# A change to a kernel

A Trainium2 kernel in raw Bass. Each change is traced through the code before it is run; then its result is given, and at the end why.

## The inputs

From the reference program:

~~~python
kernel_name = 'mk_xattn_ffn_d1_seqx_r4_8e2e26'
~~~

The reference program's inputs, by name, type and shape:

~~~text
x: float32 [4, 512, 256]
ctx_768: float32 [4, 512, 192]
L0_xattn_Wq: float32 [256, 256]
L0_xattn_bq: float32 [256]
L0_xattn_Wk: float32 [192, 256]
L0_xattn_bk: float32 [256]
L0_xattn_Wv: float32 [192, 256]
L0_xattn_bv: float32 [256]
L0_ffn_Wr: float32 [8, 256]
L0_ffn_W1: float32 [8, 1024, 256]
L0_ffn_b1: float32 [8, 1024]
L0_ffn_W2: float32 [8, 256, 1024]
L0_ffn_b2: float32 [8, 256]
~~~

## The kernel

This version passes the check below. Parts that the changes do not touch are left out, as marked.

~~~python
import math
from contextlib import ExitStack
import concourse.bass as bass
from concourse import mybir
F32 = mybir.dt.float32
F16 = mybir.dt.float16
BF16 = mybir.dt.bfloat16
I32 = mybir.dt.int32
ALU = mybir.AluOpType
ACT = mybir.ActivationFunctionType
AX = mybir.AxisListType
P = 128
B, LQ, D = 4, 512, 256
LK, TXT = 512, 192
E, M = 8, 1024
EPS = 1e-5
LEAST = -3e38
SCALE = float(D) ** -0.5
QT = LQ // P
KT = LK // P
NT = B * QT
DC = D // P
MC = M // P
TXT2 = TXT - P
N = NT * P
META = 4
ROW = D + META
TR = 2 * P
REGION = TR + N
UNITS = 2 * E
RING = 3
QUARTERS = 4
MQ = MC // QUARTERS
EARLY = -(-(2 * (B - 1) * LQ - E * (TR - 1)) // TR)
BLOCKS = (2 * N - EARLY * TR + E * (P - 1)) // P
SINGLES = E - 1
PAIRS = (BLOCKS - SINGLES) // 2
LATE = PAIRS + SINGLES
SLOTS = EARLY + LATE
SEG = 2 * E
XB = 2
MB = 4
def expert_tiles():
    pairs = [(s,) for s in range(EARLY + PAIRS)]
    singles = list(range(EARLY + PAIRS, SLOTS))
    return pairs + [tuple(singles[k:k + 2]) for k in range(0, SINGLES, 2)]
TILES = expert_tiles()
NTILES = len(TILES)
def is_pair(t):
    return TILES[t][0] < EARLY + PAIRS
def halves(t):
    return 2 if is_pair(t) else len(TILES[t])
BEFORE = [sum(halves(k) for k in range(t)) for t in range(NTILES + 1)]
def projection_order():
    def steps(name, b, count):
        return [(name, b, k) for k in range(count)]
    order = steps("k", 0, DC) + steps("v", 0, KT) + steps("xt", 0, DC) + steps("q", 0, DC)
    for b in range(B):
        u = QT * b
        if b:
            order += steps("sum", u - 1, 1) + steps("x2t", b - 1, DC) + steps("logits", b - 1, 1)
        order += steps("sum", u, 1)
        if b + 1 < B:
            order += steps("k", b + 1, DC) + steps("sum", u + 1, 1) + steps("xt", b + 1, DC)
            order += steps("v", b + 1, KT) + steps("sum", u + 2, 1) + steps("q", b + 1, DC)
        if b:
            order += steps("rank", b - 1, 1)
    order += steps("sum", UNITS - 3, 1) + steps("sum", UNITS - 2, 1) + steps("sum", UNITS - 1, 1)
    order += steps("x2t", B - 1, DC) + steps("logits", B - 1, 1) + steps("rank", B - 1, 1)
    return {use: n for n, use in enumerate(order)}
def taken_by_vector(use, n):
    return use[0] == "rank" or (use[0] in ("v", "q") and n % 2 == 1)
def build(nc, x, ctxT, Wq, bq, Wk, bk, Wv, bv, WrT, W1T, b1, W2T, b2, rows, out):
    uses = projection_order()
    with ExitStack() as ctx:
        def psum(name, shape, dt=F32):
            return ctx.enter_context(nc.psum_tensor(name, shape, dt))
        def sem(name):
            return ctx.enter_context(nc.semaphore(name))
        def sb(name, shape, dt=F32, scope=ctx):
            return scope.enter_context(nc.sbuf_tensor(name, shape, dt))
        w1h = sb("w1h", [P, E, DC * M], F16)
        w1l = sb("w1l", [P, E, DC * M], F16)
        w2h = sb("w2h", [P, E, MC * D], F16)
        w2l = sb("w2l", [P, E, MC * D], F16)
        ident = sb("ident", [P, P])
        before = sb("before", [P, P], BF16)
# ... lines 88 to 93 left out
        lane = sb("lane", [P, 2])
        spare = sb("spare", [P, 2], I32)
        b1_sb = sb("b1_sb", [P, E, MC])
# ... lines 97 to 108 left out
        up = sb("up", [P, UNITS, 2], I32)
        down = sb("down", [P, UNITS, 2], I32)
# ... lines 111 to 114 left out
        expert_of = sb("expert_of", [P, SLOTS], I32)
        row_of = sb("row_of", [P, SLOTS], I32)
        rank_of = sb("rank_of", [P, SLOTS])
        again = sb("again", [P, SLOTS])
        have, whole, units, pairs = (sb(name, [P, E], I32) for name in ("have", "whole", "units", "pairs"))
# ... lines 120 to 149 left out
        xm = sb("xm", [P, MB, 2, META])
        gates = sb("gates", [P, 4, 2])
        attn = ExitStack()
        def sa(name, shape, dt=F32):
            return sb(name, shape, dt, attn)
# ... lines 155 to 178 left out
        gh = sm("gh", [P, 2, MC, TR], F16)
        gl = sm("gl", [P, 2, MC, TR], F16)
        xT = sm("xT", [P, XB, 2 * DC, TR], F16)
# ... lines 182 to 189 left out
        h_ps = [s_ps[0], s_ps[1], t_ps[0], t_ps[1]]
        y_ps = o_ps
# ... lines 192 to 235 left out
        tables_ready = sem("tables_ready")
# ... lines 237 to 239 left out
        xt_in = [sem(f"xt_in{i}") for i in range(XB)]
        meta_in = [sem(f"meta_in{i}") for i in range(MB)]
        h_full = sem("h_full")
        g_ready = sem("g_ready")
        gs_ready = sem("gs_ready")
        y_full = sem("y_full")
        y_ready = sem("y_ready")
        g_high = sem("g_high")
        y_biased = sem("y_biased")
        gated = sem("gated")
# ... lines 250 to 252 left out
        def unit_tiles(u):
            e = u // 2
            return (w1h[:, e, :], w1l[:, e, :]) if u % 2 == 0 else (w2h[:, e, :], w2l[:, e, :])
        def rows_in(t):
            return 16 * sum(len(TILES[k]) for k in range(t % XB, t + 1, XB))
        def metas_in(t):
            return 16 * sum(len(TILES[k]) for k in range(t % MB, t + 1, MB))
        block = ctx.enter_context(nc.Block())
        @block.sync
        def _(sp):
            def load_unit(u):
                if u >= RING:
                    sp.wait_ge(low_ready, u - RING + 1)
                src = W1T[u // 2] if u % 2 == 0 else W2T[u // 2]
                c = DC if u % 2 == 0 else MC
                sp.dma_start(staged[:, u % RING, :].rearrange("p (c n) -> p c n", c=c),
                             src.rearrange("(c p) n -> p c n", p=P)).then_inc(staged_in[u % RING], 16)
            def load_ctx(b):
                if b:
                    sp.wait_ge(proj_full, uses["v", b - 1, KT - 1] + 1)
                sp.dma_start(ctx_sb[:, 0, :], ctxT[b, 0:P, :]).then_inc(ctx_in, 16)
                sp.dma_start(ctx_sb[0:TXT2, 1, :], ctxT[b, P:TXT, :]).then_inc(ctx_in, 16)
            sp.dma_start(wk_sb[:, 0, :], Wk[0:P, :]).then_inc(wk_in, 16)
            sp.dma_start(wk_sb[0:TXT2, 1, :], Wk[P:TXT, :]).then_inc(wk_in, 16)
            load_ctx(0)
            sp.dma_start(x_sb[:, 0, :, :], x[0].rearrange("(t p) d -> p t d", p=P)).then_inc(x_in[0], 16)
            sp.dma_start(wv_sb[:, 0, :], Wv[0:P, :]).then_inc(w_in, 16)
            sp.dma_start(wv_sb[0:TXT2, 1, :], Wv[P:TXT, :]).then_inc(w_in, 16)
            sp.dma_start(wq_sb[:], Wq.rearrange("(c p) n -> p c n", p=P)).then_inc(w_in, 16)
            sp.dma_start(x_sb[:, 1, :, :], x[1].rearrange("(t p) d -> p t d", p=P)).then_inc(x_in[1], 16)
            sp.dma_start(wr_sb[:], WrT.rearrange("(c p) n -> p c n", p=P)).then_inc(wr_in, 16)
            for u in range(RING):
                load_unit(u)
            load_ctx(1)
            for u in range(RING, UNITS):
                if u % QT == 1 and u // QT + 1 < B:
                    load_ctx(u // QT + 1)
                load_unit(u)
            def load_rows(t):
                if t >= XB:
                    sp.wait_ge(h_full, QUARTERS * (t - XB + 1))
                if t >= MB:
                    sp.wait_ge(added, 16 * BEFORE[t - MB + 1])
                wide = TR if is_pair(t) else P
                for r, slot in enumerate(TILES[t]):
                    first = sp.value_load(row_of[0:1, slot:slot + 1], min_val=0, max_val=E * REGION - wide)
                    sp.dma_start_transpose(xT[:, t % XB, :, r * P:r * P + wide],
                                           rows[bass.ds(first, wide), 0:D].bitcast(F16)).then_inc(xt_in[t % XB], 16)
                    sp.dma_start(xm[:, t % MB, r:r + wide // P, :],
                                 rows[bass.ds(first, wide), D:ROW].rearrange("(h p) d -> p h d", p=P)).then_inc(meta_in[t % MB], 16)
            sp.wait_ge(tables_ready, 1)
            sp.wait_ge(pads_set, 16 * E)
            sp.wait_ge(sent[0], 16 * QT * 4)
            sp.wait_ge(sent[1], 16 * QT * 2)
            load_rows(0)
            load_rows(1)
            sp.wait_ge(low_ready, UNITS)
            sp.dma_start(b2_sb[:], b2.partition_broadcast(P)).then_inc(b2_in, 16)
            for t in range(2, EARLY):
                load_rows(t)
            sp.wait_ge(tables_ready, 2)
            for i in range(2):
                sp.wait_ge(sent[i], 16 * QT * 4)
            for t in range(EARLY, NTILES):
                load_rows(t)
            sp.wait_ge(spare_set, 16)
            sp.wait_ge(stored, 16 * B)
            sp.wait_ge(added, 16 * BEFORE[NTILES])
        @block.gpsimd
        def _(pool):
# ... lines 323 to 381 left out
            def second_over_first(b):
                pool.wait_ge(gap_ready, b + 1)
                nc.gpsimd.tensor_tensor(ratio[:], euler[:], gap[:], ALU.pow).then_inc(ratio_ready, 1)
            def send_rows(b, k):
                pool.wait_ge(gate_ready, b + 1)
                pool.wait_ge(row_split, 2 * (b + 1))
                for q in range(QT):
                    pool.indirect_dma_start(out=rows, out_offset=bass.IndirectOffsetOnAxis(ap=place[:, b, k, q:q + 1], axis=0),
                                            in_=send[b % 2][:, q, :], in_offset=None).then_inc(sent[b % 2], 16)
            rsqrt(0, 0, ln_var, ln_rstd)
            add_bv(0)
# ... lines 393 to 410 left out
            def scatter(t):
                for r in range(halves(t)):
                    pool.wait_ge(y_ready, BEFORE[t] + r + 1)
                    if r == 0 or not is_pair(t):
                        pool.wait_ge(added, 16 * (BEFORE[t] + r))
                    pool.indirect_dma_start(out=out, out_offset=bass.IndirectOffsetOnAxis(
                                                ap=xm[:, t % MB, r, META - 1:META].bitcast(I32), axis=0),
                                            in_=y2[:, t % 2, r, :], in_offset=None, compute_op=ALU.add).then_inc(added, 16)
            pool.wait_ge(stored, 16 * (B - 1))
            pool.wait_ge(spare_set, 16)
            scatter(0)
            second_over_first(B - 1)
            scatter(1)
            send_rows(B - 1, 0)
            send_rows(B - 1, 1)
            for t in range(2, EARLY):
                scatter(t)
            pool.wait_ge(stored, 16 * B)
            for t in range(EARLY, NTILES):
                scatter(t)
        @block.tensor
        def _(pe):
            pe.wait_ge(wk_in, 32)
            def begin(use):
                n = uses[use]
                if n >= 2:
                    pe.wait_ge(proj_free[n % 2], n // 2)
                return proj[n % 2]
            def taken(use):
                pe.wait_ge(proj_free[uses[use] % 2], uses[use] // 2 + 1)
            part = [P, TXT2]
            def keys(b):
                pe.wait_ge(ctx_in, 32 * (b + 1))
                for c in range(DC):
                    bank = begin(("k", b, c))
# ... lines 446 to 502 left out
            def turn_normal(b):
                pe.wait_ge(xn2_ready, b + 1)
                turn_rows("x2t", b, xn2)
            def logits(b):
                bank = begin(("logits", b, 0))
                taken(("x2t", b, 0))
                taken(("x2t", b, 1))
                for q in range(QT):
                    for c in range(DC):
                        i = nc.tensor.matmul(bank[:, q * E:(q + 1) * E], normT[:, c, q * P:(q + 1) * P],
                                             wr_sb[:, c, :], start=(c == 0), stop=(c == DC - 1))
                i.then_inc(proj_full, 1)
            def ranks(b):
                bank = begin(("rank", b, 0))
                pe.wait_ge(chosen_ready, b + 1)
                m = chosen[:].rearrange("p q e -> p (q e)")
                n = QT * E
                nc.tensor.matmul(bank[:, 0:n], before[:], m, start=True, stop=False, skip_group_check=True)
                for k in range(1, QT):
                    nc.tensor.matmul(bank[:, k * E:n], ones[:], m[:, 0:n - k * E], start=False, stop=False,
                                     skip_group_check=True)
                for k in range(QT):
                    i = nc.tensor.matmul(bank[:, n:n + E], ones[:], m[:, k * E:(k + 1) * E], start=False,
                                         stop=(k == QT - 1), skip_group_check=True)
                i.then_inc(proj_full, 1)
            def add_all(u):
                pe.wait_ge(squared, u + 1)
                bank = begin(("sum", u, 0))
                nc.tensor.matmul(bank[:, 0:2], ones32[:], sq[:, u, :], start=True, stop=True).then_inc(proj_full, 1)
# ... lines 532 to 573 left out
            add_all(UNITS - 3)
            add_all(UNITS - 2)
            add_all(UNITS - 1)
            def hidden(t, experts):
                pe.wait_ge(xt_in[t % XB], rows_in(t))
                wide = TR if is_pair(t) else P
                for m in range(MC):
                    if t and m % MQ == 0:
                        pe.wait_ge(g_ready, (t - 1) * QUARTERS + (m // MQ + 1))
                    for r, e in enumerate(experts):
                        k = 0
                        for w, x_at in ((w1h, 0), (w1h, DC), (w1l, 0)):
                            for c in range(DC):
                                at = c * M + m * P
                                to = (m % MQ) * TR + r * P
                                i = nc.tensor.matmul(h_ps[m // MQ][:, to:to + wide],
                                                     w[:, bass.ds(e, 1), at:at + P].rearrange("p a n -> p (a n)"),
                                                     xT[:, t % XB, x_at + c, r * P:r * P + wide],
                                                     start=(k == 0), stop=(k == 3 * DC - 1))
                                k += 1
                    if m % MQ == MQ - 1:
                        i.then_inc(h_full, 1)
            def second(t, experts):
                for chunks in (range(0, MC - MQ), range(MC - MQ, MC)):
                    for r in range(halves(t)):
                        e = experts[0] if is_pair(t) else experts[r]
                        if chunks[0] == 0 and t:
                            pe.wait_ge(y_ready, BEFORE[t - 1] + r + 1)
                        for m in chunks:
                            if r == 0 and m % MQ == 0:
                                pe.wait_ge(gs_ready, t * QUARTERS + (m // MQ + 1))
                            parts = ((gh, w2h), (gh, w2l), (gl, w2h))
                            for k, (l, w) in enumerate(parts):
                                i = nc.tensor.matmul(y_ps[r][:, 0:D], l[:, t % 2, m, r * P:(r + 1) * P],
                                                     w[:, bass.ds(e, 1), m * D:(m + 1) * D].rearrange("p a n -> p (a n)"),
                                                     start=(m == 0 and k == 0), stop=(m == MC - 1 and k == 2))
                        if chunks[-1] == MC - 1:
                            i.then_inc(y_full, 1)
            def experts_of(t):
                return [pe.value_load(expert_of[0:1, s:s + 1], min_val=0, max_val=E - 1) for s in TILES[t]]
            pe.wait_ge(tables_ready, 1)
            now = experts_of(0)
            pe.wait_ge(low_ready, UNITS)
            hidden(0, now)
            turn_normal(B - 1)
            logits(B - 1)
            for t in range(NTILES):
                then = None
                if t + 1 < NTILES:
                    if t + 1 == EARLY:
                        pe.wait_ge(tables_ready, 2)
                    then = experts_of(t + 1)
                    hidden(t + 1, then)
                if t == 0:
                    ranks(B - 1)
                second(t, now)
                now = then
        @block.scalar
        def _(act):
            act.dma_start(bk_sb[:], bk).then_inc(bk_in, 16)
            act.dma_start(bq_sb[:], bq).then_inc(b_in, 16)
            act.dma_start(b1_sb[:], b1).then_inc(b_in, 16)
            act.dma_start(bv_sb[:], bv.partition_broadcast(P)).then_inc(b_in, 16)
            act.wait_ge(bk_in, 16)
            def take(use, out_ap, in_ap, bias=None, scale=1.0):
                n = uses[use]
                if taken_by_vector(use, n):
                    return
                act.wait_ge(proj_full, n + 1)
                if bias is None:
                    nc.scalar.activation(out_ap, in_ap, ACT.Copy, scale=scale).then_inc(proj_free[n % 2], 1)
                else:
                    nc.scalar.activation(out_ap, in_ap, ACT.Identity, bias=bias, scale=scale).then_inc(proj_free[n % 2], 1)
            def soft(b, q):
                n = QT * b + q
                act.wait_ge(max_ready, n + 1)
                if n >= 2:
                    act.wait_ge(t_full, n - 1)
                nc.scalar.activation(probs[:, n % 2, :], s_ps[n % 2][:, 0:LK], ACT.Exp, bias=negmax[:, n:n + 1],
                                     accum_out=rowsum[:, n:n + 1]).then_inc(p_ready, 1)
# ... lines 654 to 739 left out
            high(UNITS - 1)
            nc.scalar.activation(warm[:, 1:2], warm[:, 0:1], ACT.Gelu).then_inc(warmed, 1)
            act.wait_ge(warmed, 1)
            act.wait_ge(tables_ready, 1)
            def gelus(t):
                experts = [act.value_load(expert_of[0:1, s:s + 1], min_val=0, max_val=E - 1) for s in TILES[t]]
                wide = TR if is_pair(t) else P
                for s in range(QUARTERS):
                    act.wait_ge(h_full, t * QUARTERS + (s + 1))
                    if t:
                        act.wait_ge(gs_ready, (t - 1) * QUARTERS + (s + 1))
                    for m in range(s * MQ, (s + 1) * MQ):
                        for r, e in enumerate(experts):
                            at = (m % MQ) * TR + r * P
                            i = nc.scalar.activation(g[:, m, r * P:r * P + wide], h_ps[s][:, at:at + wide], ACT.Gelu,
                                                     bias=b1_sb[:, bass.ds(e, 1), m:m + 1].rearrange("p a n -> p (a n)"),
                                                     scale=down[:, bass.ds(e * 2, 1), 0:1].rearrange("p a n -> p (a n)").bitcast(F32))
                    i.then_inc(g_ready, 1)
            for t in range(NTILES):
                if t == EARLY:
                    act.wait_ge(tables_ready, 2)
                gelus(t)
                if t == 0:
# ... lines 763 to 765 left out
        def _(dve):
            links = [0]
            def link(ins):
                links[0] += 1
                ins.then_inc(chain, 1)
                dve.wait_ge(chain, links[0])
            def set_out():
                dve.wait_ge(b_in, 48)
                dve.wait_ge(consts, 1)
                nc.vector.tensor_scalar(bqs_sb[:], bq_sb[:], SCALE, None, ALU.mult).then_inc(bqs_ready, 1)
                link(nc.vector.tensor_tensor(b1q[:], b1_sb[:], b1_sb[:], ALU.mult))
                link(nc.vector.tensor_scalar(b1q[:], b1q[:], 4.0, None, ALU.mult))
# ... lines 778 to 812 left out
            def ln2_apply(b):
                dve.wait_ge(ln2_rstd, b + 1)
                if b:
                    dve.wait_ge(proj_full, uses["x2t", b - 1, 1] + 1)
                    dve.wait_ge(row_split, 2 * b)
                for q in range(QT):
                    i = normal(1, b, q, xn2[:, q, :], x_sb[:, b % 2, q, :])
                i.then_inc(xn2_ready, 1)
# ... lines 821 to 857 left out
            def route_logits(b):
                n = uses["logits", b, 0]
                dve.wait_ge(proj_free[n % 2], n // 2 + 1)
                link(nc.vector.tensor_reduce(top[:], lg[:], AX.X, ALU.max))
                link(nc.vector.tensor_tensor(less_top[:], lg[:], wide(top[:]), ALU.subtract))
            def route_first(b):
                link(nc.vector.scalar_tensor_tensor(out=first_at[:], in0=less_top[:], scalar=0.0, in1=rank8[:],
                                                    op0=ALU.is_equal, op1=ALU.mult))
                link(nc.vector.tensor_reduce(first8[:], first_at[:], AX.X, ALU.max))
                link(nc.vector.tensor_tensor(first_one[:], rank8[:], wide(first8[:]), ALU.is_equal))
            def route_second(b):
                link(nc.vector.scalar_tensor_tensor(out=others[:], in0=first_one[:], scalar=LEAST,
                                                    in1=less_top[:], op0=ALU.mult, op1=ALU.add))
                nc.vector.tensor_reduce(gap[:], others[:], AX.X, ALU.max).then_inc(gap_ready, 1)
                dve.wait_ge(gap_ready, b + 1)
                link(nc.vector.tensor_tensor(second_at[:], others[:], wide(gap[:]), ALU.is_equal))
                link(nc.vector.tensor_tensor(second_at[:], second_at[:], rank8[:], ALU.mult))
                link(nc.vector.tensor_reduce(second8[:], second_at[:], AX.X, ALU.max))
                link(nc.vector.tensor_tensor(second_one[:], rank8[:], wide(second8[:]), ALU.is_equal))
                nc.vector.tensor_tensor(chosen[:], first_one[:], second_one[:], ALU.add).then_inc(chosen_ready, 1)
            def route_gates(b):
                if b >= 2:
                    dve.wait_ge(sent[b % 2], 32 * QT * (b // 2))
                if b == 0:
                    dve.wait_ge(pads_set, 16 * E)
                    dve.wait_ge(spare_set, 16)
                to = send[b % 2][:, :, D:ROW]
                nc.vector.tensor_copy(to[:, :, 2], first8[:])
                nc.vector.tensor_copy(to[:, :, 3].bitcast(I32), token[:, QT * b:QT * (b + 1)])
                dve.wait_ge(ratio_ready, b + 1)
                link(nc.vector.tensor_scalar(exp_sum[:], ratio[:], 1.0, None, ALU.add))
                link(nc.vector.reciprocal(exp_inv[:], exp_sum[:]))
                nc.vector.tensor_copy(to[:, :, 0], exp_inv[:])
                nc.vector.tensor_tensor(to[:, :, 1], ratio[:], exp_inv[:], ALU.mult)
            def route_places(b):
                n = uses["rank", b, 0]
                bank = proj[n % 2]
                dve.wait_ge(proj_full, n + 1)
                ahead = nextrow[:, b, :].unsqueeze(1).to_broadcast([P, QT, E])
                link(nc.vector.tensor_tensor(next_at[:], bank[:, 0:QT * E].rearrange("p (q e) -> p q e", e=E), ahead, ALU.add))
                nc.vector.tensor_tensor(nextrow[:, b + 1, :], bank[:, QT * E:QT * E + E], nextrow[:, b, :],
                                        ALU.add).then_inc(proj_free[n % 2], 1)
                nc.vector.tensor_tensor(place_of[:, 0], next_at[:], first_one[:], ALU.mult)
                link(nc.vector.tensor_tensor(place_of[:, 1], next_at[:], second_one[:], ALU.mult))
                link(nc.vector.tensor_reduce(place_sum[:], place_of[:], AX.X, ALU.add))
                nc.vector.tensor_copy(place[:, b, :, :], place_sum[:]).then_inc(gate_ready, 1)
# ... lines 904 to 994 left out
            def late_table():
                end = nextrow[:, B, :]
                link(nc.vector.scalar_tensor_tensor(out=have[:], in0=end, scalar=float(P - 1), in1=rest[:],
                                                    op0=ALU.add, op1=ALU.subtract))
                nc.vector.tensor_scalar(units[:], have[:], P.bit_length() - 1, None, ALU.logical_shift_right)
                link(nc.vector.tensor_scalar(pairs[:], have[:], P.bit_length(), None, ALU.logical_shift_right))
                nc.vector.tensor_copy(odd[:], units[:])
                link(nc.vector.tensor_scalar(lens[:, 0:E], pairs[:], 2.0, None, ALU.mult))
                nc.vector.tensor_reduce(pair_sum[:], lens[:, 0:E], AX.X, ALU.add)
                link(nc.vector.tensor_tensor(lens[:, E:SEG], odd[:], lens[:, 0:E], ALU.subtract))
                nc.vector.tensor_scalar(pair_sum[:], pair_sum[:], 0.5, None, ALU.mult)
                link(nc.vector.tensor_tensor_scan(last_seg[:], lens[:], none[:], 0.0, ALU.add, ALU.add))
                link(nc.vector.tensor_tensor(first_seg[:], last_seg[:], lens[:], ALU.subtract))
                link(nc.vector.scalar_tensor_tensor(out=late_pos[:], in0=slot_min[:], scalar=pair_sum[:], in1=slot_add[:],
                                                    op0=ALU.min, op1=ALU.add))
                link(nc.vector.tensor_tensor(late_hot[:], per_slot(late_pos[:], LATE, SEG), per_part(last_seg[:], LATE, SEG), ALU.is_ge))
                nc.vector.tensor_tensor(odd[:], lens[:, 0:E], first_seg[:, E:SEG], ALU.subtract)
                nc.vector.scalar_tensor_tensor(out=seg_row[:, 0:E], in0=first_seg[:, 0:E], scalar=-float(P), in1=rest[:],
                                               op0=ALU.mult, op1=ALU.add)
                link(nc.vector.tensor_reduce(late_seg[:], late_hot[:], AX.X, ALU.add))
                nc.vector.scalar_tensor_tensor(out=seg_row[:, E:SEG], in0=odd[:], scalar=float(P), in1=rest[:],
                                               op0=ALU.mult, op1=ALU.add)
                link(nc.vector.tensor_scalar(late_seg[:], late_seg[:], float(SEG - 1), None, ALU.min))
                nc.vector.tensor_copy(seg_end[:].rearrange("p (k e) -> p k e", k=2), per_part(end, 2, E))
                link(nc.vector.tensor_tensor(late_hot[:], per_slot(late_seg[:], LATE, SEG), per_part(seg_no[:], LATE, SEG), ALU.is_equal))
                nc.vector.tensor_tensor(late_row[:], late_hot[:], per_part(seg_row[:], LATE, SEG), ALU.mult)
                link(nc.vector.tensor_tensor(late_end[:], late_hot[:], per_part(seg_end[:], LATE, SEG), ALU.mult))
                nc.vector.tensor_reduce(late_at[:], late_row[:], AX.X, ALU.add)
                link(nc.vector.tensor_reduce(late_stop[:], late_end[:], AX.X, ALU.add))
                nc.vector.scalar_tensor_tensor(out=late_offset[:], in0=late_pos[:], scalar=float(P), in1=late_at[:],
                                               op0=ALU.mult, op1=ALU.add)
                link(nc.vector.tensor_tensor(late_stop[:], late_stop[:], slot_wide[:], ALU.subtract))
                nc.vector.tensor_scalar(late_back[:], late_seg[:], float(E), -float(E), ALU.is_ge, ALU.mult)
                link(nc.vector.tensor_tensor(late_start[:], late_offset[:], late_stop[:], ALU.min))
                link(nc.vector.tensor_tensor(late_expert[:], late_seg[:], late_back[:], ALU.add))
                nc.vector.tensor_copy(expert_of[:, EARLY:SLOTS], late_expert[:])
                nc.vector.tensor_scalar(rank_of[:, EARLY:SLOTS], late_expert[:], -1.0, float(E), ALU.mult, ALU.add)
                nc.vector.tensor_tensor(again[:, EARLY:SLOTS], late_offset[:], late_start[:], ALU.subtract)
                nc.vector.tensor_copy(row_of[:, EARLY:SLOTS], late_start[:]).then_inc(tables_ready, 1)
            aggregate(1, B - 1, stats2_ready, ln2_var)
            early_table()
# ... lines 1036 to 1042 left out
            for u in range(0, UNITS, 2):
                nc.vector.tensor_tensor(undo[:, u // 2:u // 2 + 1], down[:, u, 1:2].bitcast(F32),
                                        down[:, u + 1, 0:1].bitcast(F32), ALU.mult)
            dve.wait_ge(tables_ready, 1)
            def split(t, s, experts):
                dve.wait_ge(g_ready, t * QUARTERS + (s + 1))
                m = slice(s * MQ, (s + 1) * MQ)
                wide = TR if is_pair(t) else P
                scales = [up[:, bass.ds(e * 2, 1), 1:2].rearrange("p a n -> p (a n)").bitcast(F32) for e in experts]
                for r, by in enumerate(scales):
                    n = slice(r * P, r * P + wide)
                    i = nc.vector.tensor_scalar(gh[:, t % 2, m, n], g[:, m, n], by, None, ALU.mult)
                i.then_inc(g_high, 1)
                dve.wait_ge(g_high, t * QUARTERS + (s + 1))
                for r, by in enumerate(scales):
                    n = slice(r * P, r * P + wide)
                    i = nc.vector.scalar_tensor_tensor(out=gl[:, t % 2, m, n], in0=g[:, m, n], scalar=by, in1=gh[:, t % 2, m, n],
                                                       op0=ALU.mult, op1=ALU.subtract)
                i.then_inc(gs_ready, 1)
            def gate(t):
                dve.wait_ge(meta_in[t % MB], metas_in(t))
                for k, slot in enumerate(TILES[t]):
                    n = slice(0, 2) if is_pair(t) else slice(k, k + 1)
                    rank = rank_of[:, slot:slot + 1]
                    first, second, choice = (xm[:, t % MB, n, c] for c in range(3))
                    nc.vector.scalar_tensor_tensor(out=gates[:, 0, n], in0=choice, scalar=rank, in1=first,
                                                   op0=ALU.is_equal, op1=ALU.mult)
                    link(nc.vector.scalar_tensor_tensor(out=gates[:, 1, n], in0=choice, scalar=rank, in1=second,
                                                        op0=ALU.not_equal, op1=ALU.mult))
                    link(nc.vector.tensor_tensor(gates[:, 2, n], gates[:, 0, n], gates[:, 1, n], ALU.add))
                    i = nc.vector.scalar_tensor_tensor(out=gates[:, 3, n], in0=lane[:, 0:halves(t) if is_pair(t) else 1],
                                                       scalar=again[:, slot:slot + 1], in1=gates[:, 2, n],
                                                       op0=ALU.is_ge, op1=ALU.mult)
                i.then_inc(gated, 1)
            def result(t, r, e):
                dve.wait_ge(y_full, BEFORE[t] + r + 1)
                nc.vector.scalar_tensor_tensor(out=y1[:, r, :], in0=y_ps[r][:, 0:D], scalar=undo[:, bass.ds(e, 1)],
                                               in1=b2_sb[:, bass.ds(e, 1), :].rearrange("p a n -> p (a n)"),
                                               op0=ALU.mult, op1=ALU.add).then_inc(y_biased, 1)
                dve.wait_ge(y_biased, BEFORE[t] + r + 1)
                nc.vector.tensor_scalar(y2[:, t % 2, r, :], y1[:, r, :], gates[:, 3, r:r + 1], None,
                                        ALU.mult).then_inc(y_ready, 1)
            def results(t, experts):
                gate(t)
                if t >= 2:
                    dve.wait_ge(added, 16 * BEFORE[t - 1])
                dve.wait_ge(gated, t + 1)
                for r in range(halves(t)):
                    result(t, r, experts[0] if is_pair(t) else experts[r])
            def splits(t):
                if t == EARLY:
                    dve.wait_ge(tables_ready, 2)
                experts = [dve.value_load(expert_of[0:1, s:s + 1], min_val=0, max_val=E - 1) for s in TILES[t]]
                for s in range(QUARTERS):
                    split(t, s, experts)
                return experts
            ln2_apply(B - 1)
            now = splits(0)
            dve.wait_ge(b2_in, 16)
            route_logits(B - 1)
            route_first(B - 1)
            route_second(B - 1)
            for t in range(NTILES):
                then = splits(t + 1) if t + 1 < NTILES else None
                results(t, now)
                now = then
                if t == 0:
                    route_gates(B - 1)
                    route_places(B - 1)
                if t == 1:
                    late_table()
def kernel(x, ctx_768, L0_xattn_Wq, L0_xattn_bq, L0_xattn_Wk, L0_xattn_bk, L0_xattn_Wv, L0_xattn_bv,
           L0_ffn_Wr, L0_ffn_W1, L0_ffn_b1, L0_ffn_W2, L0_ffn_b2):
    import numpy as np
    from concourse import bacc
    from concourse.bass_utils import run_bass_kernel_spmd
    def lay(a, *axes):
        a = np.asarray(a)
        return np.ascontiguousarray(a.transpose(*axes) if axes else a)
    arrays = {
        "x": lay(x),
        "ctxT": lay(ctx_768, 0, 2, 1),
        "Wq": lay(L0_xattn_Wq),
        "bq": lay(np.asarray(L0_xattn_bq).reshape(DC, P), 1, 0),
        "Wk": lay(L0_xattn_Wk),
        "bk": lay(np.asarray(L0_xattn_bk).reshape(DC, P), 1, 0),
        "Wv": lay(L0_xattn_Wv),
        "bv": lay(L0_xattn_bv),
        "WrT": lay(L0_ffn_Wr, 1, 0),
        "W1T": lay(L0_ffn_W1, 0, 2, 1),
        "b1": lay(np.asarray(L0_ffn_b1).reshape(E, MC, P), 2, 0, 1),
        "W2T": lay(L0_ffn_W2, 0, 2, 1),
        "b2": lay(L0_ffn_b2),
    }
    nc = bacc.Bacc("TRN2", target_bir_lowering=False, num_devices=1)
    args = [nc.dram_tensor(n, a.shape, mybir.dt.from_np(a.dtype), kind="ExternalInput").ap() for n, a in arrays.items()]
    out = nc.dram_tensor("out", (N + TR, D), F32, kind="ExternalOutput").ap()
    rows = nc.dram_tensor("rows", (E * REGION, ROW), F32).ap()
    build(nc, *args, rows, out)
    r = run_bass_kernel_spmd(nc, [arrays], core_ids=[0])
    return r.results[0]["out"][:N].reshape(B, LQ, D)
~~~

## The check

Each version is built for the chip and then run in the instruction-level simulator with its race detector on. The run must end, and the outputs must be finite and agree with the reference within bounds. A version can fail by a data race, a semaphore race, a deadlock, NaN or inf, wrong values, a read of memory that it has not written, or a refusal by the build. The simulator fills memory that was never written with NaN and refuses most reads of bytes that still belong to an earlier tile.

## Change 1, to the kernel above

~~~diff
--- before.py
+++ after.py
@@ -29,8 +29,7 @@
 REGION = TR + N
 UNITS = 2 * E
 RING = 3
-QUARTERS = 4
-MQ = MC // QUARTERS
+MQ = MC // 4
 EARLY = -(-(2 * (B - 1) * LQ - E * (TR - 1)) // TR)
 BLOCKS = (2 * N - EARLY * TR + E * (P - 1)) // P
 SINGLES = E - 1
@@ -41,16 +40,24 @@
 XB = 2
 MB = 4
 def expert_tiles():
-    pairs = [(s,) for s in range(EARLY + PAIRS)]
+    pairs = list(range(EARLY + PAIRS))
     singles = list(range(EARLY + PAIRS, SLOTS))
-    return pairs + [tuple(singles[k:k + 2]) for k in range(0, SINGLES, 2)]
+    alone = EARLY + PAIRS - SINGLES - 1
+    return pairs[:alone] + [s for both in zip(pairs[alone:-1], singles) for s in both] + pairs[-1:]
 TILES = expert_tiles()
 NTILES = len(TILES)
 def is_pair(t):
-    return TILES[t][0] < EARLY + PAIRS
+    return TILES[t] < EARLY + PAIRS
 def halves(t):
-    return 2 if is_pair(t) else len(TILES[t])
+    return 2 if is_pair(t) else 1
+def width(t):
+    return P * halves(t)
+def chunks(t):
+    return MQ * 2 // halves(t)
+def groups(t):
+    return MC // chunks(t)
 BEFORE = [sum(halves(k) for k in range(t)) for t in range(NTILES + 1)]
+GROUPS = [sum(groups(k) for k in range(t)) for t in range(NTILES + 1)]
 def projection_order():
     def steps(name, b, count):
         return [(name, b, k) for k in range(count)]
@@ -254,9 +261,11 @@
             e = u // 2
             return (w1h[:, e, :], w1l[:, e, :]) if u % 2 == 0 else (w2h[:, e, :], w2l[:, e, :])
         def rows_in(t):
-            return 16 * sum(len(TILES[k]) for k in range(t % XB, t + 1, XB))
+            return 16 * (t // XB + 1)
         def metas_in(t):
-            return 16 * sum(len(TILES[k]) for k in range(t % MB, t + 1, MB))
+            return 16 * (t // MB + 1)
+        def split_of(t, m):
+            return GROUPS[t] + m // chunks(t) + 1
         block = ctx.enter_context(nc.Block())
         @block.sync
         def _(sp):
@@ -290,16 +299,15 @@
                 load_unit(u)
             def load_rows(t):
                 if t >= XB:
-                    sp.wait_ge(h_full, QUARTERS * (t - XB + 1))
+                    sp.wait_ge(h_full, GROUPS[t - XB + 1])
                 if t >= MB:
                     sp.wait_ge(added, 16 * BEFORE[t - MB + 1])
-                wide = TR if is_pair(t) else P
-                for r, slot in enumerate(TILES[t]):
-                    first = sp.value_load(row_of[0:1, slot:slot + 1], min_val=0, max_val=E * REGION - wide)
-                    sp.dma_start_transpose(xT[:, t % XB, :, r * P:r * P + wide],
-                                           rows[bass.ds(first, wide), 0:D].bitcast(F16)).then_inc(xt_in[t % XB], 16)
-                    sp.dma_start(xm[:, t % MB, r:r + wide // P, :],
-                                 rows[bass.ds(first, wide), D:ROW].rearrange("(h p) d -> p h d", p=P)).then_inc(meta_in[t % MB], 16)
+                slot, wide = TILES[t], width(t)
+                first = sp.value_load(row_of[0:1, slot:slot + 1], min_val=0, max_val=E * REGION - wide)
+                sp.dma_start_transpose(xT[:, t % XB, :, 0:wide],
+                                       rows[bass.ds(first, wide), 0:D].bitcast(F16)).then_inc(xt_in[t % XB], 16)
+                sp.dma_start(xm[:, t % MB, 0:halves(t), :],
+                             rows[bass.ds(first, wide), D:ROW].rearrange("(h p) d -> p h d", p=P)).then_inc(meta_in[t % MB], 16)
             sp.wait_ge(tables_ready, 1)
             sp.wait_ge(pads_set, 16 * E)
             sp.wait_ge(sent[0], 16 * QT * 4)
@@ -411,19 +419,18 @@
             def scatter(t):
                 for r in range(halves(t)):
                     pool.wait_ge(y_ready, BEFORE[t] + r + 1)
-                    if r == 0 or not is_pair(t):
+                    if r == 0:
                         pool.wait_ge(added, 16 * (BEFORE[t] + r))
                     pool.indirect_dma_start(out=out, out_offset=bass.IndirectOffsetOnAxis(
                                                 ap=xm[:, t % MB, r, META - 1:META].bitcast(I32), axis=0),
                                             in_=y2[:, t % 2, r, :], in_offset=None, compute_op=ALU.add).then_inc(added, 16)
+            second_over_first(B - 1)
             pool.wait_ge(stored, 16 * (B - 1))
             pool.wait_ge(spare_set, 16)
             scatter(0)
-            second_over_first(B - 1)
-            scatter(1)
             send_rows(B - 1, 0)
             send_rows(B - 1, 1)
-            for t in range(2, EARLY):
+            for t in range(1, EARLY):
                 scatter(t)
             pool.wait_ge(stored, 16 * B)
             for t in range(EARLY, NTILES):
@@ -574,47 +581,45 @@
             add_all(UNITS - 3)
             add_all(UNITS - 2)
             add_all(UNITS - 1)
-            def hidden(t, experts):
-                pe.wait_ge(xt_in[t % XB], rows_in(t))
-                wide = TR if is_pair(t) else P
-                for m in range(MC):
-                    if t and m % MQ == 0:
-                        pe.wait_ge(g_ready, (t - 1) * QUARTERS + (m // MQ + 1))
-                    for r, e in enumerate(experts):
-                        k = 0
-                        for w, x_at in ((w1h, 0), (w1h, DC), (w1l, 0)):
-                            for c in range(DC):
-                                at = c * M + m * P
-                                to = (m % MQ) * TR + r * P
-                                i = nc.tensor.matmul(h_ps[m // MQ][:, to:to + wide],
-                                                     w[:, bass.ds(e, 1), at:at + P].rearrange("p a n -> p (a n)"),
-                                                     xT[:, t % XB, x_at + c, r * P:r * P + wide],
-                                                     start=(k == 0), stop=(k == 3 * DC - 1))
-                                k += 1
-                    if m % MQ == MQ - 1:
-                        i.then_inc(h_full, 1)
-            def second(t, experts):
-                for chunks in (range(0, MC - MQ), range(MC - MQ, MC)):
-                    for r in range(halves(t)):
-                        e = experts[0] if is_pair(t) else experts[r]
-                        if chunks[0] == 0 and t:
-                            pe.wait_ge(y_ready, BEFORE[t - 1] + r + 1)
-                        for m in chunks:
-                            if r == 0 and m % MQ == 0:
-                                pe.wait_ge(gs_ready, t * QUARTERS + (m // MQ + 1))
-                            parts = ((gh, w2h), (gh, w2l), (gl, w2h))
-                            for k, (l, w) in enumerate(parts):
-                                i = nc.tensor.matmul(y_ps[r][:, 0:D], l[:, t % 2, m, r * P:(r + 1) * P],
-                                                     w[:, bass.ds(e, 1), m * D:(m + 1) * D].rearrange("p a n -> p (a n)"),
-                                                     start=(m == 0 and k == 0), stop=(m == MC - 1 and k == 2))
-                        if chunks[-1] == MC - 1:
-                            i.then_inc(y_full, 1)
-            def experts_of(t):
-                return [pe.value_load(expert_of[0:1, s:s + 1], min_val=0, max_val=E - 1) for s in TILES[t]]
+            def hidden(t, e, piece):
+                m, part = piece // 2, piece % 2
+                if piece == 0:
+                    pe.wait_ge(xt_in[t % XB], rows_in(t))
+                group = GROUPS[t] + m // chunks(t)
+                if m % chunks(t) == 0 and part == 0 and group >= 4:
+                    pe.wait_ge(g_ready, group - 3)
+                to = (m % chunks(t)) * width(t)
+                for k in range(part * 3, part * 3 + 3):
+                    w, x_at = ((w1h, 0), (w1h, DC), (w1l, 0))[k // DC]
+                    c = k % DC
+                    at = c * M + m * P
+                    i = nc.tensor.matmul(h_ps[group % 4][:, to:to + width(t)],
+                                         w[:, bass.ds(e, 1), at:at + P].rearrange("p a n -> p (a n)"),
+                                         xT[:, t % XB, x_at + c, 0:width(t)],
+                                         start=(k == 0), stop=(k == 3 * DC - 1))
+                if m % chunks(t) == chunks(t) - 1 and part == 1:
+                    i.then_inc(h_full, 1)
+            def second(t, e, r, m):
+                if m == 0 and t:
+                    last = max(k for k in range(t) if halves(k) > r)
+                    pe.wait_ge(y_biased, BEFORE[last] + r + 1)
+                if r == 0 and m % chunks(t) == 0:
+                    pe.wait_ge(gs_ready, split_of(t, m))
+                parts = ((gh, w2h), (gh, w2l), (gl, w2h))
+                for k, (l, w) in enumerate(parts):
+                    i = nc.tensor.matmul(y_ps[r][:, 0:D], l[:, t % 2, m, r * P:(r + 1) * P],
+                                         w[:, bass.ds(e, 1), m * D:(m + 1) * D].rearrange("p a n -> p (a n)"),
+                                         start=(m == 0 and k == 0), stop=(m == MC - 1 and k == 2))
+                if m == MC - 1:
+                    i.then_inc(y_full, 1)
+            def expert(t):
+                slot = TILES[t]
+                return pe.value_load(expert_of[0:1, slot:slot + 1], min_val=0, max_val=E - 1)
             pe.wait_ge(tables_ready, 1)
-            now = experts_of(0)
+            now = expert(0)
             pe.wait_ge(low_ready, UNITS)
-            hidden(0, now)
+            for piece in range(2 * MC):
+                hidden(0, now, piece)
             turn_normal(B - 1)
             logits(B - 1)
             for t in range(NTILES):
@@ -622,11 +627,16 @@
                 if t + 1 < NTILES:
                     if t + 1 == EARLY:
                         pe.wait_ge(tables_ready, 2)
-                    then = experts_of(t + 1)
-                    hidden(t + 1, then)
-                if t == 0:
-                    ranks(B - 1)
-                second(t, now)
+                    then = expert(t + 1)
+                each = 2 // halves(t)
+                for r in range(halves(t)):
+                    for m in range(MC):
+                        if t + 1 < NTILES:
+                            for piece in range(each * (r * MC + m), each * (r * MC + m + 1)):
+                                hidden(t + 1, then, piece)
+                        second(t, now, r, m)
+                    if t == 0 and r == 0:
+                        ranks(B - 1)
                 now = then
         @block.scalar
         def _(act):
@@ -742,18 +752,18 @@
             act.wait_ge(warmed, 1)
             act.wait_ge(tables_ready, 1)
             def gelus(t):
-                experts = [act.value_load(expert_of[0:1, s:s + 1], min_val=0, max_val=E - 1) for s in TILES[t]]
-                wide = TR if is_pair(t) else P
-                for s in range(QUARTERS):
-                    act.wait_ge(h_full, t * QUARTERS + (s + 1))
+                slot = TILES[t]
+                e = act.value_load(expert_of[0:1, slot:slot + 1], min_val=0, max_val=E - 1)
+                for s in range(groups(t)):
+                    group = GROUPS[t] + s
+                    act.wait_ge(h_full, group + 1)
                     if t:
-                        act.wait_ge(gs_ready, (t - 1) * QUARTERS + (s + 1))
-                    for m in range(s * MQ, (s + 1) * MQ):
-                        for r, e in enumerate(experts):
-                            at = (m % MQ) * TR + r * P
-                            i = nc.scalar.activation(g[:, m, r * P:r * P + wide], h_ps[s][:, at:at + wide], ACT.Gelu,
-                                                     bias=b1_sb[:, bass.ds(e, 1), m:m + 1].rearrange("p a n -> p (a n)"),
-                                                     scale=down[:, bass.ds(e * 2, 1), 0:1].rearrange("p a n -> p (a n)").bitcast(F32))
+                        act.wait_ge(gs_ready, split_of(t - 1, (s + 1) * chunks(t) - 1))
+                    for m in range(s * chunks(t), (s + 1) * chunks(t)):
+                        at = (m % chunks(t)) * width(t)
+                        i = nc.scalar.activation(g[:, m, 0:width(t)], h_ps[group % 4][:, at:at + width(t)], ACT.Gelu,
+                                                 bias=b1_sb[:, bass.ds(e, 1), m:m + 1].rearrange("p a n -> p (a n)"),
+                                                 scale=down[:, bass.ds(e * 2, 1), 0:1].rearrange("p a n -> p (a n)").bitcast(F32))
                     i.then_inc(g_ready, 1)
             for t in range(NTILES):
                 if t == EARLY:
@@ -1044,36 +1054,26 @@
                 nc.vector.tensor_tensor(undo[:, u // 2:u // 2 + 1], down[:, u, 1:2].bitcast(F32),
                                         down[:, u + 1, 0:1].bitcast(F32), ALU.mult)
             dve.wait_ge(tables_ready, 1)
-            def split(t, s, experts):
-                dve.wait_ge(g_ready, t * QUARTERS + (s + 1))
-                m = slice(s * MQ, (s + 1) * MQ)
-                wide = TR if is_pair(t) else P
-                scales = [up[:, bass.ds(e * 2, 1), 1:2].rearrange("p a n -> p (a n)").bitcast(F32) for e in experts]
-                for r, by in enumerate(scales):
-                    n = slice(r * P, r * P + wide)
-                    i = nc.vector.tensor_scalar(gh[:, t % 2, m, n], g[:, m, n], by, None, ALU.mult)
-                i.then_inc(g_high, 1)
-                dve.wait_ge(g_high, t * QUARTERS + (s + 1))
-                for r, by in enumerate(scales):
-                    n = slice(r * P, r * P + wide)
-                    i = nc.vector.scalar_tensor_tensor(out=gl[:, t % 2, m, n], in0=g[:, m, n], scalar=by, in1=gh[:, t % 2, m, n],
-                                                       op0=ALU.mult, op1=ALU.subtract)
-                i.then_inc(gs_ready, 1)
+            def split(t, s, e):
+                dve.wait_ge(g_ready, GROUPS[t] + s + 1)
+                m, n = slice(s * chunks(t), (s + 1) * chunks(t)), slice(0, width(t))
+                by = up[:, bass.ds(e * 2, 1), 1:2].rearrange("p a n -> p (a n)").bitcast(F32)
+                nc.vector.tensor_scalar(gh[:, t % 2, m, n], g[:, m, n], by, None, ALU.mult).then_inc(g_high, 1)
+                dve.wait_ge(g_high, GROUPS[t] + s + 1)
+                nc.vector.scalar_tensor_tensor(out=gl[:, t % 2, m, n], in0=g[:, m, n], scalar=by, in1=gh[:, t % 2, m, n],
+                                               op0=ALU.mult, op1=ALU.subtract).then_inc(gs_ready, 1)
             def gate(t):
                 dve.wait_ge(meta_in[t % MB], metas_in(t))
-                for k, slot in enumerate(TILES[t]):
-                    n = slice(0, 2) if is_pair(t) else slice(k, k + 1)
-                    rank = rank_of[:, slot:slot + 1]
-                    first, second, choice = (xm[:, t % MB, n, c] for c in range(3))
-                    nc.vector.scalar_tensor_tensor(out=gates[:, 0, n], in0=choice, scalar=rank, in1=first,
-                                                   op0=ALU.is_equal, op1=ALU.mult)
-                    link(nc.vector.scalar_tensor_tensor(out=gates[:, 1, n], in0=choice, scalar=rank, in1=second,
-                                                        op0=ALU.not_equal, op1=ALU.mult))
-                    link(nc.vector.tensor_tensor(gates[:, 2, n], gates[:, 0, n], gates[:, 1, n], ALU.add))
-                    i = nc.vector.scalar_tensor_tensor(out=gates[:, 3, n], in0=lane[:, 0:halves(t) if is_pair(t) else 1],
-                                                       scalar=again[:, slot:slot + 1], in1=gates[:, 2, n],
-                                                       op0=ALU.is_ge, op1=ALU.mult)
-                i.then_inc(gated, 1)
+                slot, n = TILES[t], slice(0, halves(t))
+                rank = rank_of[:, slot:slot + 1]
+                first, second, choice = (xm[:, t % MB, n, c] for c in range(3))
+                nc.vector.scalar_tensor_tensor(out=gates[:, 0, n], in0=choice, scalar=rank, in1=first,
+                                               op0=ALU.is_equal, op1=ALU.mult)
+                link(nc.vector.scalar_tensor_tensor(out=gates[:, 1, n], in0=choice, scalar=rank, in1=second,
+                                                    op0=ALU.not_equal, op1=ALU.mult))
+                link(nc.vector.tensor_tensor(gates[:, 2, n], gates[:, 0, n], gates[:, 1, n], ALU.add))
+                nc.vector.scalar_tensor_tensor(out=gates[:, 3, n], in0=lane[:, n], scalar=again[:, slot:slot + 1],
+                                               in1=gates[:, 2, n], op0=ALU.is_ge, op1=ALU.mult).then_inc(gated, 1)
             def result(t, r, e):
                 dve.wait_ge(y_full, BEFORE[t] + r + 1)
                 nc.vector.scalar_tensor_tensor(out=y1[:, r, :], in0=y_ps[r][:, 0:D], scalar=undo[:, bass.ds(e, 1)],
@@ -1082,35 +1082,43 @@
                 dve.wait_ge(y_biased, BEFORE[t] + r + 1)
                 nc.vector.tensor_scalar(y2[:, t % 2, r, :], y1[:, r, :], gates[:, 3, r:r + 1], None,
                                         ALU.mult).then_inc(y_ready, 1)
-            def results(t, experts):
+            def results_begin(t):
                 gate(t)
                 if t >= 2:
                     dve.wait_ge(added, 16 * BEFORE[t - 1])
                 dve.wait_ge(gated, t + 1)
-                for r in range(halves(t)):
-                    result(t, r, experts[0] if is_pair(t) else experts[r])
-            def splits(t):
-                if t == EARLY:
-                    dve.wait_ge(tables_ready, 2)
-                experts = [dve.value_load(expert_of[0:1, s:s + 1], min_val=0, max_val=E - 1) for s in TILES[t]]
-                for s in range(QUARTERS):
-                    split(t, s, experts)
-                return experts
+            def expert(t):
+                slot = TILES[t]
+                return dve.value_load(expert_of[0:1, slot:slot + 1], min_val=0, max_val=E - 1)
+            now = expert(0)
             ln2_apply(B - 1)
-            now = splits(0)
+            for s in range(groups(0)):
+                split(0, s, now)
             dve.wait_ge(b2_in, 16)
             route_logits(B - 1)
             route_first(B - 1)
             route_second(B - 1)
             for t in range(NTILES):
-                then = splits(t + 1) if t + 1 < NTILES else None
-                results(t, now)
-                now = then
+                then = None
+                if t + 1 < NTILES:
+                    if t + 1 == EARLY:
+                        dve.wait_ge(tables_ready, 2)
+                    then = expert(t + 1)
+                    for s in range(groups(t + 1) // 2):
+                        split(t + 1, s, then)
+                results_begin(t)
+                if is_pair(t):
+                    result(t, 0, now)
+                if t + 1 < NTILES:
+                    for s in range(groups(t + 1) // 2, groups(t + 1)):
+                        split(t + 1, s, then)
                 if t == 0:
                     route_gates(B - 1)
                     route_places(B - 1)
+                result(t, halves(t) - 1, now)
                 if t == 1:
                     late_table()
+                now = then
 def kernel(x, ctx_768, L0_xattn_Wq, L0_xattn_bq, L0_xattn_Wk, L0_xattn_bk, L0_xattn_Wv, L0_xattn_bv,
            L0_ffn_Wr, L0_ffn_W1, L0_ffn_b1, L0_ffn_W2, L0_ffn_b2):
     import numpy as np
~~~

### Trace

1. The diff, hunk by hunk.
 - Constants: `QUARTERS` goes. `TILES` becomes a flat list of slots. `width`, `chunks`, `groups` and `GROUPS` are new.
 - `rows_in`, `metas_in`: one DMA of each kind per tile. `split_of` is new.
 - sync `load_rows`: one transpose into `xT`, one load into `xm`, wait on `h_full` by `GROUPS`.
 - gpsimd: the wait on `added` only at r == 0. `second_over_first(B - 1)` moves before `scatter(0)`, and `send_rows` before `scatter(1)`.
 - tensor: `hidden` is cut into 16 pieces on a four-bank ring, interleaved with `second`. `y_ps` reuse waits on `y_biased` instead of `y_ready`. `ranks` comes after half 0 of tile 0.
 - scalar: `gelus` runs by groups.
 - vector: `split` by group; splits of t+1 in two halves, around `result(t, 0)` for a pair; routing before the last result.

2. Numbers. `EARLY` = ceil(1032/256) = 5; `BLOCKS` = 3832//128 = 29; `PAIRS` = 11, `SINGLES` = 7, `SLOTS` = 23. `alone` = 16-7-1 = 8. `TILES` = 0..7, 8, 16, 9, 17, ..., 14, 22, 15, so 23 entries and every slot once. t = 9, 11, ..., 21 are single and t = 22 is a pair. Pair: width 256, chunks 2, groups 4. Single: width 128, chunks 4, groups 2. Both fill 512 fp32 columns, one 2 KiB bank. `GROUPS[9]` = 36, `GROUPS[10]` = 38, `GROUPS[11]` = 42.

3. Do singles and pairs share the h banks safely? `pe.wait_ge(g_ready, group - 3)` means gelu of group-4 is complete. Group 38 (t=10, s=0) uses bank 2 and waits for `g_ready` 35, which is group 34, also bank 2. Scalar reads `h_ps[group % 4]` after `h_full` group+1. No read meets a write in one bank. For t=0 groups 0..3 use the old banks in the old order.

4. Are accumulation groups cut badly? Part 0 takes k=0..2 and part 1 takes k=3..5; `start` is at k=0 and `stop` at k=5. With a pair, `second` runs between them, but in `y_ps`, another tensor from `h_ps`. In one h bank the next start comes only after the prior columns have stopped. The Trainium skill's PSUM page says `first_mm` clears written-bits across the bank, not data, so closed columns keep their sums. At `ranks`, piece 7 (part 1) has just closed. `k // DC` gives the three (w, x_at) in the former order.

5. `g` has one buffer. `gelus(t)` waits `split_of(t - 1, (s + 1) * chunks(t) - 1)`. For t=9, s=0 it writes m 0..3 and waits for the split of t=8 holding m=3: `GROUPS[8]`+2 = 34. For t=10, s=2 (m 4,5) it waits `GROUPS[9]`+2 = 38. Columns 128:256 were last read by the splits of t=8, earlier on the same counter. Closed.

6. `gh`/`gl` at t%2: could `split(t)` overwrite what `second(t-2)` still reads? The first piece of `hidden(t)` is issued in iteration t-1, after all of `second(t-2)`. `h_full` for tile t then leads to `g_ready` and the split. The TensorE page of the Trainium skill states that matmuls complete in program order, so this closes.

7. `y_ps` and `y1`. `y_biased` is incremented by the instruction that reads `y_ps[r]`, so for the bank it is enough. For t=10, r=1, `last` is 8 and the wait is `BEFORE[8]`+2; for r=0 `last` is 9, `BEFORE[9]`+1. Results increment in exactly that order, and vector waits on each one.
 The old wait on `y_ready` also ordered the read of `y1` before its next write. Is that lost? Between `result(t-1, 0)` and `result(t, 0)` stand gate(t)'s links and `dve.wait_ge(gated, t + 1)`, each met only by a later instruction of the same in-order queue. At t=22, with no split between, the gate still stands there. `late_table` uses the same form: `units` is unlinked and read after the link on `pairs`. The order remains.

8. `y2`, `gates`, `xm`. `result(t)` waits `added` 16*`BEFORE[t-1]`, so the scatter of t-2 has landed. The next scatter waits for all earlier ones, and the two halves of one pair are the only ones in flight together, so the threshold is not met early. `gates[:, 3]` is rewritten only after links. `load_rows(t)` waits for the scatter of t-4 before it refills `xm`, and for the `h_full` of t-2 before `xT`. `rows_in(4)` = 48 for tiles 0, 2, 4; `metas_in(8)` = 48 for tiles 0, 4, 8. Each semaphore's previous DMA has been waited for before the next is issued.

9. Deadlock at t=0. Vector: splits 1/0 and 1/1, result(0,0), splits 1/2 and 1/3, `route_gates`, `route_places`, result(0,1). `route_gates` waits `ratio_ready` 4. Could the pool be held in `scatter(0)`, which needs `y_ready` 2 from result(0,1)? No: `second_over_first(B - 1)` now runs first and needs only `gap_ready` 4, produced before the loop. `route_places` needs `ranks`, issued after half 0; `chosen_ready` 4 was also given before the loop. Splits 1/2 and 1/3 need pieces 8..15, issued in half 1, whose second matmuls wait for nothing new. Closed.

10. Middle trips. t=8 pair, 9 single: half 0 issues pieces 0..7, the whole of group 36; split(9,0) follows; result(8,0); half 1 gives group 37; split(9,1); result(8,1). t=9 single, 10 pair: two pieces per m. Group 40 waits `g_ready` 37, group 41 waits 38; the gelus of tile 9 that give these need only tile 8's splits. `second(9,0,4)` waits `gs_ready` 38, given in iteration 8. t=22: no hidden; splits done in iteration 21. No cycle.

11. Late tiles. `load_rows(5)` needs `tables_ready` 2, reached at the end of vector iteration 1, and `sent` 256 each, that of `sent[1]` from `send_rows(3)`, which needs `gate_ready` 4 and `row_split` 8. Pool reaches it after `scatter(0)`; vector iteration 1 does not wait on `added`. Iteration 2 needs `added` 32, which is `scatter(0)`. Good.

12. Does `send_rows(3)`, now before `scatter(1)`, strike early row loads? The early tiles are 5, the count of full 256-row blocks guaranteed after three batches; batch 3 writes at `nextrow` and beyond. In the older order `load_rows(4)` was already unordered against these sends. `early_table` is left out, but the overlap is of the same kind, over disjoint rows.

13. Left out: `split_rows`, `high`, `early_table`, and scalar's lines after `gelus(0)`. Their positions do not change, and `turn_normal` and `logits` still precede `hidden(1)`. `second(0, 0, 0)` now follows only one piece of `hidden(1)`, but it waits `gs_ready` 1, which vector gives after attention and `ln2_apply`. The removed `QUARTERS` appears in no printed remaining line.

14. Single operands: `lane[:, 0:1]`, `gates[:, ., 0:1]`, `xm[:, ., 0:1, :]` and `xT[..., 0:128]` match in shape and are written before they are read. The order of slots alters only the order of additions into `out`; `again` is held per slot. Dropping the wait at r == 1 affects pairs only as before, since singles have one half.

15. Weighing: no fault found. The riskiest change is reuse of `y_ps` and `y1` under `y_biased`, closed by `dve.wait_ge(gated, t + 1)` for `y1` and by the increment on the reading instruction for the bank. The forecast is a pass, with the remaining doubt in unseen lines.

Verdict before the run: it passes the check (chance of passing: 86 in 100).

### Result

The version passed the check. It also gave the right result on a Trainium2 chip.

## Why change 1 passed

A near version deadlocked:

~~~text
DeadlockException: Deadlock detected!
simulate(): machine quiescent with 25 timeline(s) still parked — deadlock:
  core 0 I-10674: parked on SemWait { wait: SyncWait { sync_type: semaphore, id: 134, ant_name: Some("ratio_ready"), wait_mode: sem_ge_imm, wait_value: Some(4), wait_reg: None }, receive_overhead_ns: 7 }
  core 0 I-193: parked on SemWait { wait: SyncWait { sync_type: semaphore, id: 159, ant_name: Some("h_full"), wait_mode: sem_ge_imm, wait_value: Some(12), wait_reg: None }, receive_overhead_ns: 0 }
[cut]
~~~

From that version to this one:

~~~diff
--- before.py
+++ after.py
@@ -425,12 +425,11 @@
                                                 ap=xm[:, t % MB, r, META - 1:META].bitcast(I32), axis=0),
                                             in_=y2[:, t % 2, r, :], in_offset=None, compute_op=ALU.add).then_inc(added, 16)
+            second_over_first(B - 1)
             pool.wait_ge(stored, 16 * (B - 1))
             pool.wait_ge(spare_set, 16)
             scatter(0)
-            second_over_first(B - 1)
-            scatter(1)
             send_rows(B - 1, 0)
             send_rows(B - 1, 1)
-            for t in range(2, EARLY):
+            for t in range(1, EARLY):
                 scatter(t)
             pool.wait_ge(stored, 16 * B)
~~~

The easiest place to break is the order of Pool work against the Vector queue at tile 0. After the change, Vector runs `route_gates(B - 1)` and `route_places(B - 1)` before `result(t, halves(t) - 1, now)`. So y_ready reaches 2 only after `dve.wait_ge(ratio_ready, b + 1)` with b = 3, a wait for 4. `scatter(0)` has two halves, and its second waits y_ready 2.

Here `second_over_first(B - 1)` stands before `scatter(0)`. It needs only gap_ready 4, given by `route_second(B - 1)` ahead of the tile loop, so the ring never closes.

The near version has `scatter(0)` first. Pool waits for y_ready 2, Vector waits for ratio_ready 4, and only Pool's next call would raise it. The message prints that wait. The parked `h_full` wait for 12 is likely sync's `load_rows(4)`, for `GROUPS[3]` = 12. Tensor stops at `second(1, now, 1, 0)`, on y_biased 2, with h_full at 10.

The rule comes from the code: each queue runs its waits in order, and a wait must not stand ahead of the work that feeds it. The kernel before the change also had `scatter(0)` first. It was protected because `results(t, now)` finished both halves before `route_gates(B - 1)`. Moving `scatter(1)` behind the sends is not shown to be needed for the pass (not run alone).

The trace in hindsight. The forecast was right. Step 9 decided it: it asked whether Pool could be held in `scatter(0)` on y_ready 2 and closed that with `second_over_first(B - 1)` running first on gap_ready 4. That is the ring in which the near version stopped. Step 15 named reuse of `y_ps` and `y1` as the riskiest change, though the near run points to the Pool order. Step 12 rested on the left-out `early_table` for its disjoint rows, and step 13 on left-out positions. The pass settles those doubts for the check's inputs, and the chip run gave the right result.

To carry over. When a queue's side work (here routing) is moved between the two halves of a tile's result, check that the other engine issues the work feeding it before it waits for the tile's last half.
